# Moving the preparation of the second-layer bias halves from the attention phase to the point just before the expert loop, on ScalarE and VectorE

A Trainium2 kernel in raw Bass, reviewed for correctness before it was run.

## The reference

~~~python
import numpy as np
import jax
import jax.numpy as jnp
def _softmax(x, axis=-1):
    return jax.nn.softmax(x, axis=axis)
def _gelu(x):
    return jax.nn.gelu(x, approximate=True)
def _silu(x):
    return jax.nn.silu(x)
def _sigmoid(x):
    return jax.nn.sigmoid(x)
def _layernorm(x, axis=-1, eps=1e-05):
    m = jnp.mean(x, axis=axis, keepdims=True)
    v = jnp.var(x, axis=axis, keepdims=True)
    return (x - m) / jnp.sqrt(v + eps)
def _scatter_add(tgt, idx, src, axis=0):
    return tgt.at[idx].add(src)
def _segment_sum(src, seg, n):
    return jax.ops.segment_sum(src, seg, n)
kernel_name = 'mk_gnn_ffn_d1_gnn_r8_dfbb2b'
def setup_inputs(seed: int=0):
    np.random.seed(seed)
    _w = jnp.asarray
    def _rec_inputs():
        import jax
        import jax.numpy as jnp
        _gk = jax.random.key(seed)
        x = -0.0003713 + 1 * jax.random.normal(jax.random.fold_in(_gk, 1), (6250, 256), jnp.float32)
        src = jax.random.randint(jax.random.fold_in(_gk, 2), (100000,), 0, 6250, jnp.int32)
        dst = jnp.minimum((6250 * jax.random.uniform(jax.random.fold_in(_gk, 3), (100000,)) ** 2.0).astype(jnp.int32), 49999)
        _o = jnp.argsort(dst, stable=True)
        src = src[_o]
        dst = dst[_o]
        return (x, src, dst)
    x, src, dst = _rec_inputs()
    def _L0_gnn_setup():
        import jax, jax.numpy as jnp
        import numpy as np
        N, IN_CH, HEADS, OUT_CH, E = (6250, 256, 4, 64, 100000)
        key = jax.random.key(seed)
        k1, k2, k3, k4, k5 = jax.random.split(key, 5)
        x = jax.random.normal(k1, (N, IN_CH), dtype=jnp.float32)
        edge_index = jax.random.randint(k2, (2, E), 0, N, dtype=jnp.int64)
        bw = float(np.sqrt(6.0 / (IN_CH + HEADS * OUT_CH)))
        ba = float(np.sqrt(6.0 / (HEADS + OUT_CH)))
        weight = jax.random.uniform(k3, (IN_CH, HEADS * OUT_CH), jnp.float32, -bw, bw)
        attn_l = jax.random.uniform(k4, (HEADS, OUT_CH), jnp.float32, -ba, ba)
        attn_r = jax.random.uniform(k5, (HEADS, OUT_CH), jnp.float32, -ba, ba)
        return {'x': x, 'edge_index': edge_index, 'weight': weight, 'attn_l': attn_l, 'attn_r': attn_r}
    _L0_gnn_all = _L0_gnn_setup()
    _L0_gnn_in = {k: v for k, v in _L0_gnn_all.items() if k in ('weight', 'attn_l', 'attn_r')}
    del _L0_gnn_all
    def _L0_ffn_setup():
        import jax, jax.numpy as jnp
        import numpy as np
        NUM_EXPERTS = 8
        TOP_K = 2
        B, S, D = (8, 1024, 256)
        def _moe(tokens, router_w, w1, b1, w2, b2):
            N = tokens.shape[0]
            E = router_w.shape[0]
            logits = tokens.astype(jnp.float32) @ router_w.astype(jnp.float32).T
            probs = jax.nn.softmax(logits, axis=-1)
            rw, re = jax.lax.top_k(probs, TOP_K)
            if TOP_K > 1:
                rw = rw / jnp.maximum(rw.sum(-1, keepdims=True), 1e-12)
            rw = rw.astype(tokens.dtype)
            combine = jnp.zeros((N, E), tokens.dtype).at[jnp.arange(N)[:, None], re].set(rw)
            out = tokens
            for e in range(E):
                h = jax.nn.gelu(tokens @ w1[e] + b1[e], approximate=False)
                y = h @ w2[e] + b2[e]
                out = out + combine[:, e:e + 1] * y
            return out
        key = jax.random.key(seed)
        ks = jax.random.split(key, 4)
        scale = 1.0 / np.sqrt(D).astype(np.float32)
        return {'input_embeddings': jax.random.normal(ks[0], (B, S, D), jnp.float32), 'router_w': jax.random.normal(ks[1], (NUM_EXPERTS, D), jnp.float32) * scale, 'w1': jax.random.normal(ks[2], (NUM_EXPERTS, D, D), jnp.float32) * scale, 'b1': jnp.zeros((NUM_EXPERTS, D), jnp.float32), 'w2': jax.random.normal(ks[3], (NUM_EXPERTS, D, D), jnp.float32) * scale, 'b2': jnp.zeros((NUM_EXPERTS, D), jnp.float32)}
    _L0_ffn_all = _L0_ffn_setup()
    _L0_ffn_in = {k: v for k, v in _L0_ffn_all.items() if k in ('router_w', 'w1', 'b1', 'w2', 'b2')}
    del _L0_ffn_all
    return {'x': x, 'src': src, 'dst': dst, 'L0_gnn_weight': _L0_gnn_in['weight'], 'L0_gnn_attn_l': _L0_gnn_in['attn_l'], 'L0_gnn_attn_r': _L0_gnn_in['attn_r'], 'L0_ffn_router_w': _L0_ffn_in['router_w'], 'L0_ffn_w1': _L0_ffn_in['w1'], 'L0_ffn_b1': _L0_ffn_in['b1'], 'L0_ffn_w2': _L0_ffn_in['w2'], 'L0_ffn_b2': _L0_ffn_in['b2']}
def reference(x, src, dst, L0_gnn_weight, L0_gnn_attn_l, L0_gnn_attn_r, L0_ffn_router_w, L0_ffn_w1, L0_ffn_b1, L0_ffn_w2, L0_ffn_b2):
    import jax
    import jax.numpy as jnp
    def _L0_gnn_ref(x, edge_index, weight, attn_l, attn_r):
        import jax, jax.numpy as jnp
        import numpy as np
        N, IN_CH, HEADS, OUT_CH, E = (6250, 256, 4, 64, 100000)
        heads, out_ch = attn_l.shape
        n = x.shape[0]
        xt = jnp.matmul(x, weight).reshape(-1, heads, out_ch)
        row, col = (edge_index[0], edge_index[1])
        alpha_l = jnp.einsum('ehd,hd->eh', xt[row], attn_l)
        alpha_r = jnp.einsum('ehd,hd->eh', xt[col], attn_r)
        alpha = jax.nn.softmax(jax.nn.leaky_relu(alpha_l + alpha_r, 0.01), axis=1)
        tmp = jnp.einsum('nh,nhd->nd', alpha[:n], xt[col[:n]])
        out = jnp.broadcast_to(tmp[:, None, :], (n, heads, out_ch))
        return out.reshape(n, heads * out_ch)
    def _L0_ffn_ref(input_embeddings, router_w, w1, b1, w2, b2):
        import jax, jax.numpy as jnp
        import numpy as np
        NUM_EXPERTS = 8
        TOP_K = 2
        B, S, D = (8, 1024, 256)
        def _moe(tokens, router_w, w1, b1, w2, b2):
            N = tokens.shape[0]
            E = router_w.shape[0]
            logits = tokens.astype(jnp.float32) @ router_w.astype(jnp.float32).T
            probs = jax.nn.softmax(logits, axis=-1)
            rw, re = jax.lax.top_k(probs, TOP_K)
            if TOP_K > 1:
                rw = rw / jnp.maximum(rw.sum(-1, keepdims=True), 1e-12)
            rw = rw.astype(tokens.dtype)
            combine = jnp.zeros((N, E), tokens.dtype).at[jnp.arange(N)[:, None], re].set(rw)
            out = tokens
            for e in range(E):
                h = jax.nn.gelu(tokens @ w1[e] + b1[e], approximate=False)
                y = h @ w2[e] + b2[e]
                out = out + combine[:, e:e + 1] * y
            return out
        b, s, d = input_embeddings.shape
        tokens = input_embeddings.reshape(b * s, d)
        return _moe(tokens, router_w, w1, b1, w2, b2).reshape(b, s, d)
    edge_index = jnp.stack([src, dst])
    x = x + _L0_gnn_ref(_layernorm(x, axis=-1), edge_index, L0_gnn_weight, L0_gnn_attn_l, L0_gnn_attn_r)
    x = x + _L0_ffn_ref(_layernorm(x, axis=-1)[None], L0_ffn_router_w, L0_ffn_w1, L0_ffn_b1, L0_ffn_w2, L0_ffn_b2)[0]
    return x
_drawn_inputs = setup_inputs
def setup_inputs(seed=0):
    import zlib
    import numpy as np
    out = dict(_drawn_inputs(seed))
    spreads = {'L0_ffn_b1': (0.0, 0.353), 'L0_ffn_b2': (0.0, 0.1)}
    factors = {}
    for name, (base, spread) in spreads.items():
        noise = np.random.default_rng([zlib.crc32(name.encode()), seed]).standard_normal(out[name].shape)
        drawn = base * np.exp(spread * noise) if base else spread * noise
        out[name] = jnp.asarray(drawn.astype(out[name].dtype))
    for name, factor in factors.items():
        out[name] = (out[name] * factor).astype(out[name].dtype)
    return out
~~~

## The kernel before

This version passed the check below.

Parts that the change does not touch are left out, as marked.

~~~python
import itertools
import concourse.bass as bass
from concourse import mybir
from contextlib import ExitStack
N, D, H, C, E = 6250, 256, 4, 64, 8
P = 128
KT = D // P
TILES = -(-N // P)
GT = 7
GROUPS = TILES // GT
LAST = N - (P - 1) * TILES
TAIL = N - (TILES - 1) * P
EPS = 1e-5
SLOPE = 0.01
SPLIT = 64.0
UNSPLIT = 1.0 / (SPLIT * SPLIT)
H_SPLIT = 8.0
H_UNSPLIT = 1.0 / (H_SPLIT * SPLIT)
LOW = -1e30
ROUND = 12582912.0
RSTD, SHIFT, COMB = D, D + 1, D + 2
ROW = D + 2 + E
RING = 2 * GT
PIECES = 2 * E
STAGE = 4
DUMMY = TILES
EXT = D + 2 * H
EARLY = 3
XT_RING = 3
PACE = 5
HEAD_PIECES = 2
VARS = 2 * GT + GT
XPAIRS = -(-GT // 2)
assert HEAD_PIECES + 2 * GROUPS == PIECES
EDGES = 100000
assert P * TILES <= EDGES
assert TILES == GROUPS * GT and 0 < LAST < TILES and TAIL <= P
def walk():
    order = [(0, v) for v in range(1, E)]
    left = [p for p in itertools.combinations(range(E), 2) if p not in order]
    def extend(path, rest):
        if not rest:
            return path
        for p in rest:
# ... lines 45 to 50 left out
PAIRS = walk()
NP = len(PAIRS)
NEW = [None] + [next(e for e in PAIRS[j] if e not in PAIRS[j - 1]) for j in range(1, NP)]
SEEN = [max((k for k in range(j) if NEW[j] in PAIRS[k]), default=-1) for j in range(1, NP)]
assert len(set(PAIRS)) == NP == E * (E - 1) // 2
EXTRAS = NP - 1
PREPS = EXTRAS + TILES
PICKS = TILES + EXTRAS
ITEMS = [(k, None) for k in range(EXTRAS)] + [(EXTRAS + q, n) for q in range(TILES) for n in range(2)]
ROWS_RING = 8
X2_RING = 4
SCATTER_LAG = 7
PACK = 4
WORDS = -(-TILES // PACK)
EXTRA_WORDS = -(-EXTRAS // PACK)
LAG = 2
COUPLES = (TILES + 1) // 2
MARKED = (0, 4, 8, 12, 16, 20, 23, 25)
MARKS = len(MARKED) - 1
assert MARKED[-1] == COUPLES
RINGS = 3
WIDE = 96
APART = 16
def build(nc, x, src, dst, weight, attn_l, attn_r, router_w, w1, b1, w2, b2, out):
    fp32, fp16 = mybir.dt.float32, mybir.dt.float16
    i32, u32 = mybir.dt.int32, mybir.dt.uint32
    ALU = mybir.AluOpType
    ACT = mybir.ActivationFunctionType
    X = mybir.AxisListType.X
    ENG = mybir.EngineType
    table = nc.dram_tensor("token_table", (P * TILES, ROW), fp32, kind="Internal").ap()
    ctx = ExitStack()
    with ctx:
        def sb(name, shape, dt=fp32):
            return ctx.enter_context(nc.sbuf_tensor(name, shape, dt))
        def sem(name):
            return ctx.enter_context(nc.semaphore(name))
        def sems(name, n):
            return [sem(f"{name}{i}") for i in range(n)]
        bank = [ctx.enter_context(nc.psum_tensor(f"bank{i}", [P, 512], fp32)) for i in range(8)]
# ... lines 91 to 334 left out
        SUMS = {}
# ... lines 336 to 459 left out
        def _(act):
# ... lines 461 to 480 left out
                    at_least(act, s_prod, g - 1)
                nc.scalar.copy(xta[:, g % 2, t % GT, :], bank[2 + t % 2][:, 0:EXT]).then_inc(s_xta, 1)
            def edge_exp(g):
                act.wait_ge(s_shift, g + 1)
                nc.scalar.activation(expo[:], shifted[:], ACT.Exp).then_inc(s_exp, 1)
            def x1_to_sbuf(g, n, begin, end):
                act.wait_ge(s_x1tr, g * XPAIRS + n + 1)
                if n == 0:
                    at_least(act, s_logit, g)
                nc.scalar.copy(x1T[:, begin:end, :, :].rearrange("p t k c -> p (t k c)"),
                               bank[4 + (g * XPAIRS + n) % 2][:, 0:(end - begin) * D]).then_inc(s_x1sb, 1)
            def roots(g):
                act.wait_ge(s_var, g + 1)
                only = slice(2 * GT, VARS) if g == GROUPS else slice(0, VARS)
                nc.scalar.activation(root[:, only], var[:, only], ACT.Sqrt).then_inc(s_root, 1)
                nc.scalar.activation(spare[:, 1:2], spare[:, 0:1], ACT.Exp)
            def second_biases():
                act.wait_ge(s_small, 16 * 4)
                act.wait_ge(s_const, 4)
                nc.scalar.activation(b2_hi[32:33, :, :].rearrange("p e d -> p (e d)"), b2_in[32:33, :, :].rearrange("p e d -> p (e d)"),
                                     ACT.Copy, scale=SPLIT).then_inc(s_b2_hi, 1)
                nc.scalar.activation(b2_parts[0:1, :, :].rearrange("p e d -> p (e d)"), b2_in[0:1, :, :].rearrange("p e d -> p (e d)"),
                                     ACT.Copy, scale=SPLIT)
            def gap_to_exp(g):
                act.wait_ge(s_gap, g + 1)
                nc.scalar.activation(gap_exp[:], gap[:], ACT.Exp).then_inc(s_gapexp, 1)
            ring_end = RING * 2 * D
            x_end = ring_end + 2 * GT * D
            def clear(begin, end):
                nc.scalar.activation(flat_acc[:, begin:end].rearrange("p (n c) -> p n c", c=P),
                                     ident[:].unsqueeze(1).to_broadcast([P, (end - begin) // P, P]), ACT.Copy, scale=0.0).then_inc(s_zero, 1)
            act.wait_ge(s_mid, 1)
            for k in range(KT):
                last = nc.scalar.copy(w_ext[:, k, 0:D], bank[4 + k][:, 0:D])
            last.then_inc(s_mid_sb, 1)
            for n in range(HEAD_PIECES):
                piece_hi(n)
            act.wait_ge(s_const, 3)
            nc.scalar.activation(spare[:, 1:2], spare[:, 0:1], ACT.Sqrt)
            for t in range(GT):
                edge_to_sbuf(t)
                if t == GT - 1:
                    roots(0)
                if t > 0:
                    projection_to_sbuf(t - 1)
            projection_to_sbuf(GT - 1)
            for g in range(GROUPS):
                more = g + 1 < GROUPS
                nxt = (g + 1) * GT
                if more:
                    edge_to_sbuf(nxt)
                if g == 0:
                    edge_exp(g)
                    second_biases()
                if more:
                    edge_to_sbuf(nxt + 1)
                    projection_to_sbuf(nxt)
                else:
                    for n in pieces_of(g):
                        piece_hi(n)
                if g > 0:
                    edge_exp(g)
                if more:
                    edge_to_sbuf(nxt + 2)
                    projection_to_sbuf(nxt + 1)
                if g > 0:
                    gap_to_exp(g - 1)
                nc.scalar.activation(spare[:, 1:2], spare[:, 0:1], ACT.Sqrt)
                if more:
                    for t in range(3, GT - 1):
                        edge_to_sbuf(nxt + t)
                        projection_to_sbuf(nxt + t - 1)
                if more:
                    for n in pieces_of(g):
                        piece_hi(n)
                else:
                    act.wait_ge(s_stat, TILES)
                    clear(0, ring_end // 2)
                for n, (begin, end) in enumerate(pairs_of_tiles()):
                    x1_to_sbuf(g, n, begin, end)
                    if n == 1 and more:
                        edge_to_sbuf(nxt + GT - 1)
                roots(g + 1)
                if more:
                    projection_to_sbuf(nxt + GT - 2)
                    projection_to_sbuf(nxt + GT - 1)
            clear(ring_end // 2, ring_end)
            gap_to_exp(GROUPS - 1)
            clear(ring_end, x_end)
            act.wait_ge(s_comb, GROUPS)
            clear(x_end, (TILES + 1) * D)
            nc.scalar.activation(spare_out[:], iota_p[:, 0:1], ACT.Gelu)
            for m in range(MARKS):
                sl = slice(MARKED[m], MARKED[m + 1])
                act.wait_ge(s_tiled, m + 1)
                nc.scalar.activation(tile_val[:, sl, 0, :, :], tile_hot[:, sl, :, :], ACT.Copy, scale=iota_p[:, 0:1]).then_inc(s_val_p, 1)
            act.wait_ge(s_order, 1)
            nc.scalar.copy(order_t[:], bank[1][0:2 * TILES, 0:P]).then_inc(s_order_t, 1)
            def sorted_normal(k):
                act.wait_ge(s_rows[k % ROWS_RING], 16 * (k // ROWS_RING + 1))
                row = rows[:, k % ROWS_RING, :]
                nc.scalar.activation(x2[:, k % X2_RING, :], row[:, 0:D], ACT.Identity,
                                     bias=row[:, SHIFT:SHIFT + 1], scale=row[:, RSTD:RSTD + 1]).then_inc(s_x2, 1)
            def sorted_hi(k):
                act.wait_ge(s_back, k + 1)
                nc.scalar.activation(x2T[:, k % X2_RING, 0, :], bank[6 + k % 2][:, 0:D], ACT.Copy, scale=SPLIT).then_inc(s_sx_hi, 1)
            def hidden(i, bias_of):
                for f in range(KT):
                    nc.scalar.lower_ap(bias_of(f))
                act.wait_ge(s_h, i + 1)
                for f in range(KT):
                    last = nc.scalar.activation(h32[:, i % RINGS, f * P:(f + 1) * P], bank[i % RINGS][:, f * P:(f + 1) * P], ACT.Gelu,
                                                bias=bias_of(f), scale=UNSPLIT)
                last.then_inc(s_gelu, 1)
            def hidden_hi(i):
                act.wait_ge(s_gelu, i + 1)
                nc.scalar.activation(h_hi[:, i % RINGS, :], h32[:, i % RINGS, :], ACT.Copy, scale=H_SPLIT).then_inc(s_hhi, 1)
            experts = {}
            def load_experts():
                _, words = nc.values_load_multi_w_load_instructions(
                    expert_of[0:1, :], engines=[ENG.Activation], min_val=0, max_val=64 ** PACK - 1,
                    skip_runtime_bounds_check_because="sums of the steps of a walk over the pairs are experts")
                for q in range(TILES):
                    word, at = words[q // PACK], 6 * (q % PACK)
                    experts[q] = [(word >> at) & (E - 1), (word >> (at + 3)) & (E - 1)]
            def name_experts(q):
                experts[q] = [nc.scalar.snap(e) for e in experts[q]]
            for k in range(2):
                sorted_hi(k)
            for i, (k, n) in enumerate(ITEMS):
                q = k - EXTRAS
                if n is None:
                    e = NEW[k + 1]
                    hidden(i, lambda f: b1_col[:, e * KT + f:e * KT + f + 1])
                else:
                    e = experts[q][n]
                    hidden(i, lambda f: b1_col[:, bass.ds(e * KT + f, 1)])
                if n != 1 and k + 2 < PREPS:
                    sorted_hi(k + 2)
                hidden_hi(i)
                if n != 1:
                    if EXTRAS <= k + 3 < PREPS:
                        sorted_normal(k + 3)
                    if k == EXTRAS - 2:
                        act.wait_ge(s_uv_sb, 1)
                        load_experts()
                    if 0 <= q + 1 < TILES:
                        name_experts(q + 1)
        @block.vector
        def _(dve):
            setup = Chain(dve, v_setup)
            nc.vector.memset(centre_off[:], -1.0 / D)
            dve.wait_ge(s_const, 7)
# ... lines 634 to 651 left out
            for j in range(1, NP):
                nc.vector.memset(seen[:, j:j + 1], float(SEEN[j - 1] + 1))
            setup(nc.vector.memset(running[:, 0, :], 0.0))
            setup.ready()
            for part in (0, 32):
                setup(nc.vector.memset(eights[part:part + 1, :], H_SPLIT))
            setup.ready()
            dve.sem_inc(s_memsets, 1)
            def piece_lo(n):
# ... lines 661 to 668 left out
            def attention_columns():
                dve.wait_ge(s_attn, 32)
                dve.wait_ge(s_mid_sb, 1)
                for n, to in enumerate((w_ext[:, :, D:D + H], w_left[:, :, 0:H])):
                    setup.ready()
                    setup(nc.vector.tensor_tensor(attn_prod[:], w_ext[:, :, 0:D].rearrange("p k (h c) -> p k h c", h=H),
                                                  attn[:, n, :, :].unsqueeze(1).to_broadcast([P, KT, H, C]), ALU.mult))
                    setup.ready()
                    setup(nc.vector.tensor_reduce(to, attn_prod[:], X, ALU.add))
                setup.ready()
                dve.sem_inc(s_score_w, 1)
            def small_inputs():
# ... lines 681 to 684 left out
            def router_columns():
                dve.wait_ge(s_router, 1)
                nc.vector.tensor_copy(router_t[:, :, 0:E], bank[7][:, 0:KT * E].rearrange("p (k e) -> p k e", k=KT)).then_inc(s_turned_sb, 1)
            def second_biases():
                dve.wait_ge(s_b2_hi, 1)
                setup(nc.vector.scalar_tensor_tensor(out=b2_parts[32:33, :, :].rearrange("p e d -> p (e d)"),
                                                     in0=b2_in[32:33, :, :].rearrange("p e d -> p (e d)"), scalar=SPLIT,
                                                     in1=b2_hi[32:33, :, :].rearrange("p e d -> p (e d)"),
                                                     op0=ALU.mult, op1=ALU.subtract))
            def early_constants():
                dve.wait_ge(s_const, 9)
                setup(nc.vector.tensor_scalar(valid[:], token[:], float(N), None, ALU.is_lt))
                setup(nc.vector.tensor_copy(before16[:], before[:]))
                setup.ready()
                setup(nc.vector.tensor_scalar(shift_out[:], valid[:], 8192.0, -8192.0, ALU.mult, ALU.add))
                dve.sem_inc(s_memsets, 1)
            def pick_constants():
                dve.wait_ge(s_const, 14)
                both = slice(0, 2 * TILES)
                setup(nc.vector.memset(tile16[:, :, 1], 0.0))
                setup(nc.vector.memset(lane16[:, :, 1], 0.0))
                setup(nc.vector.tensor_scalar(part_of[:], iota_p[both, :], float(TILES), None, ALU.is_ge))
                setup.ready()
                setup(nc.vector.scalar_tensor_tensor(out=tile_row[:], in0=part_of[:], scalar=-float(TILES), in1=iota_p[both, :],
                                                     op0=ALU.mult, op1=ALU.add))
                setup(nc.vector.tensor_scalar(tile_step[:], part_of[:], 1.0 - TILES, float(TILES), ALU.mult, ALU.add))
                setup.ready()
                setup(nc.vector.tensor_scalar(pick[:, 0:TILES], iota[both, 0:TILES], tile_row[:, 0:1], tile_step[:, 0:1],
                                              ALU.is_equal, ALU.mult))
            def edge_stats(t):
# ... lines 715 to 731 left out
            def step(g):
                now, past, more = g < GROUPS, g > 0, g + 1 < GROUPS
                b, q = g % 2, 1 - g % 2
                first, last = 0 if now else 2 * GT, VARS
# ... lines 736 to 745 left out
                edge(nc.vector.tensor_tensor(newton[:, first:last], newton[:, first:last], var[:, first:last], ALU.mult))
                if past:
                    dve.wait_ge(s_logit, g)
                edge.ready()
# ... lines 750 to 754 left out
                if now:
                    edge(nc.vector.tensor_tensor(scaled[:], xta[:, b, :, D:EXT].rearrange("p t (n h) -> p t n h", n=2),
                                                 rstd[:, 0:2 * GT].rearrange("p (n t) -> p t n", n=2).unsqueeze(3).to_broadcast([P, GT, 2, H]),
                                                 ALU.mult))
                if past:
                    nc.vector.tensor_tensor(logit[:], logit_bank(g - 1), rstd[:, 2 * GT:VARS].unsqueeze(2).to_broadcast(wide),
                                            ALU.mult).then_inc(s_scaled, 1)
                    nc.vector.tensor_copy(row_out[:, q, :, RSTD], rstd[:, 2 * GT:VARS])
                if now:
                    edge.ready()
                    edge(nc.vector.tensor_tensor(score[:], scaled[:, :, 0, :], scaled[:, :, 1, :], ALU.add))
                if past:
                    dve.wait_ge(s_scaled, g)
                    route(nc.vector.tensor_reduce(best[:, 0, :], logit[:], X, ALU.max))
                    nc.vector.scalar_tensor_tensor(out=row_out[:, q, :, SHIFT], in0=mean2[:], scalar=-0.5,
                                                   in1=rstd[:, 2 * GT:VARS], op0=ALU.mult, op1=ALU.mult)
                if now:
                    edge.ready()
                    edge(nc.vector.scalar_tensor_tensor(out=lrelu[:], in0=score[:], scalar=SLOPE, in1=score[:],
                                                        op0=ALU.mult, op1=ALU.max))
                if past:
                    route.ready()
                    route(nc.vector.tensor_tensor(hit[:], logit[:], best[:, 0, :].unsqueeze(2).to_broadcast(wide), ALU.is_equal))
                if now:
                    edge.ready()
                    edge(nc.vector.tensor_reduce(top[:], lrelu[:], X, ALU.max))
                if past:
                    route.ready()
                    route(nc.vector.tensor_tensor(hit[:], hit[:], powers, ALU.mult))
                if now:
                    edge.ready()
                    nc.vector.tensor_tensor(shifted[:], lrelu[:], top[:].unsqueeze(2).to_broadcast([P, GT, H]),
                                            ALU.subtract).then_inc(s_shift, 1)
                if past:
                    route.ready()
                    route(nc.vector.tensor_reduce(key[:, 0, :], hit[:], X, ALU.max))
                    route.ready()
                    route(nc.vector.tensor_tensor(chosen[:, 0, :, :], powers, key[:, 0, :].unsqueeze(2).to_broadcast(wide), ALU.is_equal))
                if more and past:
                    edge_stats(nxt + 1)
                if not more and now:
                    for n in pieces_of(g):
                        piece_lo(n)
                if past:
                    route.ready()
                    route(nc.vector.scalar_tensor_tensor(out=rest[:].rearrange("p t e -> p (t e)"),
                                                         in0=chosen[:, 0, :, :].rearrange("p t e -> p (t e)"), scalar=LOW,
                                                         in1=logit[:].rearrange("p t e -> p (t e)"), op0=ALU.mult, op1=ALU.add))
                if now:
                    dve.wait_ge(s_exp, g + 1)
                    edge(nc.vector.tensor_reduce(total[:], expo[:], X, ALU.add))
                if past:
                    route.ready()
                    route(nc.vector.tensor_reduce(best[:, 1, :], rest[:], X, ALU.max))
                if now:
                    edge.ready()
                    edge(nc.vector.reciprocal(total[:], total[:]))
                if past:
                    route.ready()
                    nc.vector.tensor_tensor(gap[:], best[:, 1, :], best[:, 0, :], ALU.subtract).then_inc(s_gap, 1)
                    route(nc.vector.tensor_tensor(hit[:], rest[:], best[:, 1, :].unsqueeze(2).to_broadcast(wide), ALU.is_equal))
                if now:
                    edge.ready()
                    edge(nc.vector.tensor_tensor(total[:], total[:], rstd[:, 0:GT], ALU.mult))
                if past:
                    route.ready()
                    route(nc.vector.tensor_tensor(hit[:], hit[:], powers, ALU.mult))
                if now:
                    edge.ready()
                    edge(nc.vector.tensor_tensor(alpha[:], expo[:], total[:].unsqueeze(2).to_broadcast([P, GT, H]), ALU.mult))
                if past:
                    route.ready()
                    route(nc.vector.tensor_reduce(key[:, 1, :], hit[:], X, ALU.max))
                if now:
                    edge.ready()
                    nc.vector.tensor_tensor(prod[:], xta[:, b, :, 0:D].rearrange("p t (h c) -> p t h c", h=H),
                                            alpha[:].unsqueeze(3).to_broadcast([P, GT, H, C]), ALU.mult).then_inc(s_prod, 1)
                if not past:
                    second_biases()
                    edge_stats(nxt + 1)
                if past:
                    route.ready()
                    route(nc.vector.tensor_tensor(code[:], key[:, 0, :], key[:, 1, :], ALU.add))
                    nc.vector.tensor_tensor(chosen[:, 1, :, :], powers, key[:, 1, :].unsqueeze(2).to_broadcast(wide), ALU.is_equal)
                    if g * GT > LAST:
                        route.ready()
                        route(nc.vector.tensor_tensor(code[:], code[:], valid[:, (g - 1) * GT:g * GT], ALU.mult))
                    route.ready()
                    nc.vector.tensor_tensor(mine, pair_code[:].unsqueeze(1).to_broadcast([P, GT, NP]),
                                            code[:].unsqueeze(2).to_broadcast([P, GT, NP]), ALU.is_equal).then_inc(s_hot, 1)
                if now:
                    dve.wait_ge(s_prod, g + 1)
                    edge(nc.vector.tensor_tensor(half_sum[:], prod[:, :, 0:2, :], prod[:, :, 2:4, :], ALU.add))
                if past:
                    dve.wait_ge(s_hot, g)
                    route(nc.vector.tensor_reduce(group_sum[:], mine.rearrange("p t n -> p n t"), X, ALU.add))
                if now:
                    edge.ready()
                    edge(nc.vector.tensor_tensor(message[:], half_sum[:, :, 0, :], half_sum[:, :, 1, :], ALU.add))
                if past:
                    route.ready()
                    nc.vector.tensor_tensor(running[:, g, :], running[:, g - 1, :], group_sum[:], ALU.add).then_inc(s_running, 1)
                if now:
                    dve.wait_ge(s_x[b], x_count(g))
                    at_least(dve, s_store[b], 16 * (g // 2))
                    edge.ready()
                    nc.vector.tensor_tensor(row_out[:, b, :, 0:D].rearrange("p t (h c) -> p t h c", h=H),
                                            xres[:, b, :, :].rearrange("p t (h c) -> p t h c", h=H),
                                            message[:].unsqueeze(2).to_broadcast([P, GT, H, C]), ALU.add).then_inc(s_x1, 1)
                if more:
                    for t in range(2, 5):
                        edge_stats(nxt + t)
                if now:
                    dve.wait_ge(s_x1, g + 1)
                    for t in range(GT):
                        ins = nc.vector.bn_stats(stats[:, 2 * GT + t, :], row_out[:, b, t, 0:D])
                    stat(ins)
                if more:
                    edge_stats(nxt + 5)
                if more:
                    edge_stats(nxt + 6)
                if now:
                    variances(0 if more else 2 * GT, VARS, min(nxt + GT, TILES))
                if past and not now:
                    dve.wait_ge(s_total, 1)
                    nc.vector.tensor_copy(totals[:], bank[4][0:NP, 0:P]).then_inc(s_totals_sb, 1)
                if past:
                    dve.wait_ge(s_gapexp, g)
                    route(nc.vector.tensor_scalar(gap_sum[:], gap_exp[:], 1.0, None, ALU.add))
                    dve.wait_ge(s_rank, g)
                    nc.vector.tensor_tensor(ranked[:], rank_bank, mine, ALU.mult).then_inc(s_ranked, 1)
                    route.ready()
# ... lines 887 to 913 left out
            for g in range(GROUPS + 1):
# ... lines 915 to 917 left out
                if g < GROUPS - 1:
                    for n in pieces_of(g):
                        piece_lo(n)
            setup.ready()
            order_chain, cuts = Chain(dve, v_o), Chain(dve, v_c)
            order_chain(nc.vector.tensor_tensor(rank[:], rank[:], shift_out[:], ALU.add))
# ... lines 924 to 949 left out
            order_chain.ready()
            order_chain(nc.vector.scalar_tensor_tensor(out=lane_flat, in0=tile_flat, scalar=-float(P), in1=place[:],
                                                       op0=ALU.mult, op1=ALU.add))
            def marks(m):
                sl = slice(MARKED[m], MARKED[m + 1])
                return sl, MARKED[m + 1] - MARKED[m]
            def mark_tiles(m):
                sl, n = marks(m)
                nc.vector.tensor_tensor(tile_hot[:, sl, :, :], lanes[:, 0:TILES, :].unsqueeze(1).to_broadcast([P, n, TILES, 2]),
                                        tile16[:, sl, :].unsqueeze(2).to_broadcast([P, n, TILES, 2]), ALU.is_equal).then_inc(s_tiled, 1)
            dve.wait_ge(s_uv, 1)
            nc.vector.tensor_tensor(expert_parts[:].rearrange("p w n -> p (w n)")[:, 0:TILES], bank[6][0:1, 0:TILES],
                                    six_bits[:].rearrange("p w n -> p (w n)")[:, 0:TILES], ALU.mult).then_inc(s_parts, 1)
            order_chain.ready()
            mark_tiles(0)
            for g in range(MARKS):
                if g + 1 < MARKS:
                    mark_tiles(g + 1)
                sl, n = marks(g)
                nc.vector.tensor_tensor(hot[:, sl, :, :], lanes[:].unsqueeze(1).to_broadcast([P, n, P, 2]),
                                        lane16[:, sl, :].unsqueeze(2).to_broadcast([P, n, P, 2]), ALU.is_equal).then_inc(s_hotted, 1)
                dve.wait_ge(s_tiled, g + 1)
                nc.vector.tensor_tensor(tile_val[:, sl, 1, :, :], tile_hot[:, sl, :, :],
                                        columns[:, sl, :].unsqueeze(2).to_broadcast([P, n, TILES, 2]), ALU.mult).then_inc(s_val_t, 1)
                cuts.ready()
                if g == 0:
                    dve.wait_ge(s_cut_n, 1)
                    cuts(nc.vector.tensor_tensor(cut_new[:], bank[3][0:2 * TILES, 0:NP], seen[:], ALU.is_gt))
                if g == 1:
                    cuts(nc.vector.scalar_tensor_tensor(out=cut_new[:], in0=cut_lane[:], scalar=0.0, in1=cut_new[:],
                                                        op0=ALU.is_gt, op1=ALU.mult))
                if g == 2:
                    cuts(nc.vector.scalar_tensor_tensor(out=cut_new[:], in0=cut_tile[:], scalar=-float(DUMMY), in1=cut_new[:],
                                                        op0=ALU.add, op1=ALU.mult))
                if g == 3:
                    cuts(nc.vector.tensor_scalar(cut_new[:], cut_new[:], float(DUMMY), None, ALU.add))
                if g == 0:
                    dve.wait_ge(s_parts, 1)
                    cuts(nc.vector.tensor_reduce(expert_sums[:], expert_parts[:], X, ALU.add))
                if g == 1:
                    nc.vector.tensor_copy(expert_of[:], expert_sums[:]).then_inc(s_uv_sb, 1)
                if g == 4:
                    cuts(nc.vector.tensor_tensor(extra_parts[:].rearrange("p w n -> p (w n)")[:, 0:EXTRAS], cut_new[0:1, 1:NP],
                                                 six_bits[:].rearrange("p w n -> p (w n)")[:, 0:EXTRAS], ALU.mult))
                if g == 5:
                    cuts(nc.vector.tensor_reduce(extra_sums[:], extra_parts[:], X, ALU.add))
                if g == 6:
                    nc.vector.tensor_copy(extra_tile[:], extra_sums[:]).then_inc(s_extra, 1)
                if g == 4:
                    nc.vector.tensor_scalar(pick[:, TILES:PICKS], cut_new[:, 1:NP], tile_row[:, 0:1], tile_step[:, 0:1],
                                            ALU.is_equal, ALU.mult).then_inc(s_pick, 1)
            dve.wait_ge(s_picked, 1)
            nc.vector.tensor_copy(order[:], bank[4][:, 0:PICKS]).then_inc(s_order_sb, 1)
            sums = Chain(dve, s_acc)
            last_sum = {}
            experts, tiles = {}, {}
            def load_experts():
                _, words = nc.values_load_multi_w_load_instructions(
                    expert_of[0:1, :], engines=[ENG.DVE], min_val=0, max_val=64 ** PACK - 1,
                    skip_runtime_bounds_check_because="sums of the steps of a walk over the pairs are experts")
                for q in range(TILES):
                    word, at = words[q // PACK], 6 * (q % PACK)
                    experts[q] = [(word >> at) & (E - 1), (word >> (at + 3)) & (E - 1)]
            def name_experts(q):
                experts[q] = [nc.vector.snap(e) for e in experts[q]]
            def load_tiles():
                _, words = nc.values_load_multi_w_load_instructions(
                    extra_tile[0:1, :], engines=[ENG.DVE], min_val=0, max_val=64 ** PACK - 1,
                    skip_runtime_bounds_check_because="tiles' numbers, or the dummy's, as the cuts give them")
                for k in range(EXTRAS):
                    tiles[k] = (words[k // PACK] >> (6 * (k % PACK))) & 63
            def extra_normal(k):
                dve.wait_ge(s_rows[k % ROWS_RING], 16 * (k // ROWS_RING + 1))
                row = rows[:, k % ROWS_RING, :]
                nc.vector.tensor_scalar(x2[:, k % X2_RING, :], row[:, 0:D], row[:, RSTD:RSTD + 1], row[:, SHIFT:SHIFT + 1],
                                        ALU.mult, ALU.add).then_inc(s_x2_new, 1)
            def sorted_lo(k):
                dve.wait_ge(s_sx_hi, k + 1)
                nc.vector.scalar_tensor_tensor(out=x2T[:, k % X2_RING, 1, :], in0=bank[6 + k % 2][:, 0:D], scalar=SPLIT,
                                               in1=x2T[:, k % X2_RING, 0, :], op0=ALU.mult, op1=ALU.subtract).then_inc(s_sx_lo, 1)
            def add_rows(k):
                q = k - EXTRAS
                at_least(dve, s_acc, min(sums.n, SUMS[EXTRAS - 1]))
                sums(nc.vector.tensor_tensor(acc[:, q, :], acc[:, q, :], rows[:, k % ROWS_RING, 0:D], ALU.add))
            def add_normal(k):
                q = k - EXTRAS
                sums.ready()
                sums(nc.vector.tensor_tensor(acc[:, q, :], acc[:, q, :], x2[:, k % X2_RING, :], ALU.add))
                last_sum[q] = sums.n
            def hidden_lo(i):
                dve.wait_ge(s_hhi, i + 1)
                nc.vector.scalar_tensor_tensor(out=h_lo[:, i % RINGS, :], in0=h32[:, i % RINGS, :], scalar=H_SPLIT,
                                               in1=h_hi[:, i % RINGS, :], op0=ALU.mult, op1=ALU.subtract).then_inc(s_hlo, 1)
            def accumulate(i):
                k, n = ITEMS[i]
                row = rows[:, k % ROWS_RING, :]
                if n is None:
                    t = nc.s_assert_within(tiles[k], 0, DUMMY, skip_runtime_bounds_check_because="a number of a tile, or of the dummy")
                    to = acc[:, bass.ds(t, 1), :].rearrange("p t d -> p (t d)")
                    weight_of = row[:, COMB + NEW[k + 1]:COMB + NEW[k + 1] + 1]
                else:
                    to = acc[:, k - EXTRAS, :]
                    weight_of = row[:, bass.ds(experts[k - EXTRAS][n] + COMB, 1)]
                for ap in (weight_of, to):
                    nc.vector.lower_ap(ap)
                dve.wait_ge(s_y, i + 1)
                at_least(dve, s_acc, sums.n if n is None else max(SUMS[EXTRAS - 1], last_sum[k - EXTRAS]))
                sums(nc.vector.scalar_tensor_tensor(out=to, in0=bank[RINGS + i % RINGS][:, 0:D], scalar=weight_of, in1=to,
                                                    op0=ALU.mult, op1=ALU.add))
                if n is not None:
                    last_sum[k - EXTRAS] = sums.n
                assert sums.n == SUMS[i], (i, sums.n, SUMS[i])
# ... lines 1062 to 1088 left out
        def _(pe):
# ... lines 1090 to 1243 left out
            FIRST_AT = [(lo, c, f) for f in range(KT) for c in range(KT) for lo in range(2)]
            SECOND_AT = [None] + [(lo, c) for c in range(KT) for lo in range(2)]
            def address(ap, kept_in_array):
                nc.tensor.lower_ap(ap, for_matmul_weights=kept_in_array)
            def first(i, j):
                r = ITEMS[i][0] % X2_RING
                for f in range(KT):
                    parts = [(lo, half, c) for c in range(KT) for lo, half in ((0, 0), (0, 1), (1, 0))]
                    for m, (lo, half, c) in enumerate(parts):
                        last = nc.tensor.matmul(bank[i % RINGS][:, f * P:(f + 1) * P], first_weights(i, lo, c, f),
                                                x2T[:, r, half, c * P:(c + 1) * P], start=(m == 0), stop=(m == len(parts) - 1))
                        if m % 3 == 1 and j >= 0 and ITEMS[j][1] is not None:
                            at = SECOND_AT[2 * f + m // 3]
                            address(second_bias(j) if at is None else second_weights(j, *at), False)
                last.then_inc(s_h, 1)
            def second(i, j):
# ... lines 1260 to 1263 left out
                for m, (h, lo, c) in enumerate(parts):
                    if j < len(ITEMS) and ITEMS[j][1] is not None:
                        for at in FIRST_AT[m + m // 5:m + 1 + (m + 1) // 5 + (m == 5)]:
                            address(first_weights(j, *at), True)
# ... lines 1268 to 1303 left out
_INS = ['x', 'src', 'dst', 'L0_gnn_weight', 'L0_gnn_attn_l', 'L0_gnn_attn_r', 'L0_ffn_router_w', 'L0_ffn_w1',
        'L0_ffn_b1', 'L0_ffn_w2', 'L0_ffn_b2']
_OUTS = [((N, D), 'float32')]
def kernel(**inputs):
# ... lines 1308 to 1313 left out
    for name in _INS:
        a = _np.ascontiguousarray(inputs[name])
        arrays[f"in_{name}_dram"] = a
        args.append(nc.dram_tensor(f"in_{name}_dram", a.shape, _mybir.dt.from_np(a.dtype), kind="ExternalInput").ap())
    for i, (shape, dtype) in enumerate(_OUTS):
        dt = _mybir.dt.from_np(_np.dtype(dtype))
        args.append(nc.dram_tensor(f"out_{i}_dram", shape, dt, kind="ExternalOutput").ap())
# ... lines 1321 to 1325 left out
~~~

## The change

The split of `b2` into a high and a low half is not needed until the expert matmuls, so its work is taken out of the crowded first group of the attention phase. ScalarE now writes `b2_hi` and the first row of `b2_parts` after it has copied `order_t`. VectorE forms the low half after copying `order`, and `setup.ready()` closes that chain before the expert loop begins. The values and the layout of the bias halves stay the same.

~~~diff
--- before.py
+++ after.py
@@ -530,9 +530,8 @@
                 if more:
                     edge_to_sbuf(nxt)
                 if g == 0:
                     edge_exp(g)
-                    second_biases()
                 if more:
                     edge_to_sbuf(nxt + 1)
                     projection_to_sbuf(nxt)
                 else:
@@ -575,8 +574,9 @@
                 act.wait_ge(s_tiled, m + 1)
                 nc.scalar.activation(tile_val[:, sl, 0, :, :], tile_hot[:, sl, :, :], ACT.Copy, scale=iota_p[:, 0:1]).then_inc(s_val_p, 1)
             act.wait_ge(s_order, 1)
             nc.scalar.copy(order_t[:], bank[1][0:2 * TILES, 0:P]).then_inc(s_order_t, 1)
+            second_biases()
             def sorted_normal(k):
                 act.wait_ge(s_rows[k % ROWS_RING], 16 * (k // ROWS_RING + 1))
                 row = rows[:, k % ROWS_RING, :]
                 nc.scalar.activation(x2[:, k % X2_RING, :], row[:, 0:D], ACT.Identity,
@@ -828,10 +828,8 @@
                 if now:
                     edge.ready()
                     nc.vector.tensor_tensor(prod[:], xta[:, b, :, 0:D].rearrange("p t (h c) -> p t h c", h=H),
                                             alpha[:].unsqueeze(3).to_broadcast([P, GT, H, C]), ALU.mult).then_inc(s_prod, 1)
-                if not past:
-                    second_biases()
                     edge_stats(nxt + 1)
                 if past:
                     route.ready()
                     route(nc.vector.tensor_tensor(code[:], key[:, 0, :], key[:, 1, :], ALU.add))
@@ -999,8 +997,10 @@
                     nc.vector.tensor_scalar(pick[:, TILES:PICKS], cut_new[:, 1:NP], tile_row[:, 0:1], tile_step[:, 0:1],
                                             ALU.is_equal, ALU.mult).then_inc(s_pick, 1)
             dve.wait_ge(s_picked, 1)
             nc.vector.tensor_copy(order[:], bank[4][:, 0:PICKS]).then_inc(s_order_sb, 1)
+            second_biases()
+            setup.ready()
             sums = Chain(dve, s_acc)
             last_sum = {}
             experts, tiles = {}, {}
             def load_experts():
~~~

## The check

The check is the build for the chip, then a run in the instruction-level simulator with its race detector on. The run must end, and the outputs must be finite and agree with the reference within bounds. The ways it can end:

A. it passes
B. a data race: two accesses to the same memory (SBUF, PSUM or DRAM) that nothing orders, a PSUM bank conflict among them
C. a semaphore race: a wait that different increments can meet, or an increment or clear that is not ordered with a wait and can change what the wait sees
D. deadlock or hang: instructions wait on each other for ever, whether the build finds the cycle, the simulator stops, or the run times out
E. NaN or inf turns up in an output or on the way
F. wrong values: finite, but they differ from the reference by more than the check allows
G. a read of memory that was never written or still holds another tile's data, or an access out of bounds
H. the build refuses the kernel: no space, an operand or instruction that the hardware rules do not allow, or a check of the builder such as low-precision accumulation
I. the chip stops the program with an error

## The review, before the run

**The moved work itself**

- ScalarE's `second_biases()` waits on `s_small` and `s_const`, which were met long before. It signals `s_b2_hi` once and VectorE waits for 1.
- There is no cycle. ScalarE reaches the new place after `s_order`. VectorE reaches its place after `s_picked`, which should need `s_order_t`, and that is raised just before the moved call.
- PE reads `b2_parts` in the second matmul. By then it has waited on results of `sorted_lo` and `hidden_hi`, both later in their queues than the bias writes. The ScalarE row has no increment of its own, but later ScalarE increments cover it.
- `setup` is a running count, so moving one link is harmless, and `setup.ready()` follows. Whether `b2_in` or `b2_hi` shares bytes with a buffer reused by then is not visible. That is a small risk.

**The lines left behind (least trust)**

The old code in `step` was `if not past:` / `second_biases()` / `edge_stats(nxt + 1)`. The change deletes the first two lines and keeps the third at its indentation. `edge_stats(nxt + 1)` now belongs to the `if now:` block that issues `prod`. The other call, under `if more and past:`, is still there.

With N=6250, TILES=49, GT=7 and GROUPS=7, the calls become:

- g=0: once, as before.
- g=1..5: twice, for tiles 15, 22, 29, 36 and 43.
- g=6: `nxt` is 49, so `edge_stats(50)` runs for a tile that does not exist. Every other visible call in `step` is under `more`.

The body of `edge_stats` is not shown. `act.wait_ge(s_stat, TILES)` and the third argument of `variances(..., min(nxt + GT, TILES))` indicate one `s_stat` increment per tile.

**Counts at g=1**

- Tiles 0..13 give 14 increments.
- The step then runs tiles 14, 15, 15 again, 16, 17, 18, 19 and 20, making 22.
- `variances` should wait for 21. The 21st increment now comes from tile 19, so the wait no longer covers tile 20's `bn_stats`, issued immediately before.
- `stat` does not cover it either, because the `row_out` statistics precede `edge_stats(nxt + 5)` and `edge_stats(nxt + 6)`.
- `variances` therefore reads tile 20's entry in `stats` with nothing ordering it after the write. The Trainium skill's VectorE page says the DRAIN between Vector instructions does not make a same-engine read-after-write safe, and the `Chain` waits throughout this code exist for that hazard.
- The surplus grows by one per group up to g=5.

**The edge ring**

- The ring holds RING=14 tiles, so tile 15 and tile 29 share slot 1.
- If refills are released by `s_stat` alone, tile 29's gather is free after the first `edge_stats(15)`. The repeated call then reads slot 1 while that DMA may be writing it.
- The extra increment would then also free tile 16's slot for tile 30 before tile 16's statistics are taken. PE's transposes do not protect this read, since ScalarE's `edge_to_sbuf(nxt + 2)` does not wait for it.

**g=6**

`edge_stats(50)` most likely waits for a fourth load of slot 8. Only tiles 8, 22 and 36 ever load it, so VectorE would stop there. This is a real hang, but it comes five groups after the first unordered access.

**Other outcomes**

- Repeating the statistics on unchanged data would give the same numbers. Wrong values need the overwritten slot, which is itself the race.
- Modulo indexing probably keeps tile 50 inside its buffers, so a build error is unlikely.
- The two writes of tile 15's statistics are separated by `route.ready()` waits on later VectorE work, so that pair is ordered.
- A semaphore finding is possible if the repeated load wait is judged unordered with tile 29's increments.

A 0.02, B 0.66, C 0.06, D 0.19, E 0.01, F 0.03, G 0.01, H 0.02, I 0.00

Forecast: B

## The result

The version failed with a data race.

~~~text
RaceCondition: Single-core race (core 0)
READ(stats) without proper synchronization with prior op WRITE(stats) which is DVE instruction #244, but this READ is only synchronized with DVE instructions through #243.
Prior Instruction I-4285 : DVE BNStats wait:S[edge_rows_gathered6]>=64 out=[dt.float32@stats_set+36:[[126, 128], [1, 6]]] in=[dt.float32@acc_set+3072:[[12800, 128], [1, 256]]] 
Current Instruction I-4289 : DVE TensorTensor wait:S[vector_stats_chain]>=10 out=[dt.float32@apart_set:[[21, 128], [1, 21]]] in=[dt.float32@stats_set+1:[[126, 128], [6, 21]], dt.float32@stats_set+4:[[126, 128], [6, 21]]] op=AluOpType.subtract  update:S[vector_stats_chain]++1
~~~

## The repair

A later version passed the same check. Against the failing version:

~~~diff
--- before.py
+++ after.py
@@ -823,18 +823,19 @@
                     edge.ready()
                     edge(nc.vector.tensor_tensor(alpha[:], expo[:], total[:].unsqueeze(2).to_broadcast([P, GT, H]), ALU.mult))
                 if past:
                     route.ready()
                     route(nc.vector.tensor_reduce(key[:, 1, :], hit[:], X, ALU.max))
                 if now:
                     edge.ready()
                     nc.vector.tensor_tensor(prod[:], xta[:, b, :, 0:D].rearrange("p t (h c) -> p t h c", h=H),
                                             alpha[:].unsqueeze(3).to_broadcast([P, GT, H, C]), ALU.mult).then_inc(s_prod, 1)
+                if not past:
                     edge_stats(nxt + 1)
                 if past:
                     route.ready()
                     route(nc.vector.tensor_tensor(code[:], key[:, 0, :], key[:, 1, :], ALU.add))
                     nc.vector.tensor_tensor(chosen[:, 1, :, :], powers, key[:, 1, :].unsqueeze(2).to_broadcast(wide), ALU.is_equal)
                     if g * GT > LAST:
                         route.ready()
                         route(nc.vector.tensor_tensor(code[:], code[:], valid[:, (g - 1) * GT:g * GT], ALU.mult))
                     route.ready()
~~~

## Why

**The lines at fault.** Before the change, `step` held these lines:

```
if not past:
    second_biases()
    edge_stats(nxt + 1)
```

The change removed the first two and left `edge_stats(nxt + 1)` at its indentation. It then belonged to the `if now:` above it, the block that issues `prod`. The call under `if more and past:` stayed. The two calls had excluded each other, and now both run whenever `g` is 1 to 5.

**How the message comes about.**
- GT is 7, so at g=1 `nxt` is 14. Tiles 0 to 13 have been counted by then.
- The step takes the statistics of tiles 14, 15, 15 again, 16, 17, 18, 19 and 20. That is eight calls for seven tiles. Tile 14's call is in lines left out.
- `variances(0 if more else 2 * GT, VARS, min(nxt + GT, TILES))` passes 21. With one increment per tile, the 21st increment used to be tile 20's. Now it is tile 19's.

The tool text agrees with this.
- The write goes to `stats_set+36`. At six values per entry this is entry 6, the first half of a tile with `t % GT` equal to 6.
- Its input `acc_set+3072` is slot 6 of a ring whose slots hold 2·256 values (`ring_end = RING * 2 * D`). With RING equal to 14, slot 6 serves tiles 6, 20, 34 and 48.
- The wait `S[edge_rows_gathered6]>=64` fits tile 20 at 32 per load, or tile 48 at 16 per load. It would also fit tile 6 at 64 per load, but tile 6 is counted before the first surplus call.
- The reader's `S[vector_stats_chain]>=10` rules out tile 48, assuming `stat` is that chain. Its statistics come at g=5. By then steps 0 to 4 have each added at least two links, from `stat(ins)` and from the subtract itself, and g=5 has added one more. That is at least 11.

The reader subtracts over all 21 entries of `stats`, so it includes entry 6. It is ordered only through #243, one instruction before tile 20's write #244. The chain wait does not help, because `stat(ins)` precedes `edge_stats(nxt + 5)` and `edge_stats(nxt + 6)`.

**The repair.** One line, `if not past:`, is put back above the kept call. The call then runs only at g=0, where the `more and past` call does not. Each tile is counted once again, so a wait for 21 covers tile 20. This cures the fault, since the increments and the waits again mean the same tiles. It also removes the call `edge_stats(50)` at g=6.

The repair leaves the moved `second_biases()` calls and the added `setup.ready()` as they were, and that version passed. The move itself is therefore not the cause.

**Not settled.** The bodies of `edge_stats` and `variances` are not printed, so one increment per tile and a wait for exactly 21 are inferred from the numbers. It was not run far enough to show two further effects. One is whether the repeated statistics of tile 15 meet the refill of its slot. The other is whether g=6 stops. Tile 50 maps to slot 8, which only tiles 8, 22 and 36 load, giving 96 at 32 per load, while a fourth use would wait for 128.

## On a chip

The Trainium skill's VectorE page says that the DRAIN between Vector instructions does not make a same-engine read-after-write safe and reports stale reads measured on trn2, so the subtract could take old statistics for tile 20. The same page says one intervening Vector instruction removed the staleness in its measurements, so how often entry 6 would be wrong is not shown. By the code, the call for tile 50 at g=6 would probably also leave VectorE waiting for a gather that is never issued (not run).

## The review in hindsight

The forecast was right, and so was the mechanism. The deciding step was to read the orphaned line under its new owner: "`edge_stats(nxt + 1)` now belongs to the `if now:` block that issues `prod`." The review then counted increments with real tile numbers and found that "The 21st increment now comes from tile 19, so the wait no longer covers tile 20's `bn_stats`". The tool reports that read: the subtract ordered through #243, against the write #244 that decodes to tile 20.

Two further steps kept the letter right. The review checked that `stat` could not order the write, since it is issued before `edge_stats(nxt + 5)` and `edge_stats(nxt + 6)`. It also placed the likely hang at g=6, five groups after the first unordered read, and so ranked it second.

Its concern about tile 29's gather into tile 15's slot was conditional on how refills are released. The run stopped at the other race and neither confirms nor refutes it. No real flaw shows in the review.

## What to carry to other kernels

When a change deletes a condition together with part of its body, re-read each line that remains under the block that now owns it, and list on which trips it runs. If such a line increments a counting semaphore, write out the increments in program order for one trip and name the producer that meets each wait. One surplus increment lets a wait pass one producer too early, even though every later count still looks sufficient. On VectorE, program order does not replace that wait.
